# A change to a kernel

A Trainium2 kernel in raw Bass. Each change is traced through the code before it is run; then its result is given, and at the end why.

## The inputs

From the reference program:

~~~python
kernel_name = 'mk_recurrent_d1_jaxref_r2_9a3359'
_drawn_inputs = setup_inputs
def setup_inputs(seed: int=0):
    np.random.seed(seed)
    _w = jnp.asarray
    def _L0_attn_setup():
        import jax, jax.numpy as jnp
        import numpy as np
        D_MODEL = 512
        N_HEADS = 16
        D_K = D_MODEL // N_HEADS
        WINDOW = 256
        NEG_INF = -1e+30
        key = jax.random.key(seed)
        ks = jax.random.split(key, 9)
        d = D_MODEL
        scale = 0.02
        return {'x': jax.random.normal(ks[0], (1, 1024, d), dtype=jnp.float32), 'Wq': jax.random.normal(ks[1], (d, d), dtype=jnp.float32) * scale, 'bq': jax.random.normal(ks[2], (d,), dtype=jnp.float32) * scale, 'Wk': jax.random.normal(ks[3], (d, d), dtype=jnp.float32) * scale, 'bk': jax.random.normal(ks[4], (d,), dtype=jnp.float32) * scale, 'Wv': jax.random.normal(ks[5], (d, d), dtype=jnp.float32) * scale, 'bv': jax.random.normal(ks[6], (d,), dtype=jnp.float32) * scale, 'Wo': jax.random.normal(ks[7], (d, d), dtype=jnp.float32) * scale, 'bo': jax.random.normal(ks[8], (d,), dtype=jnp.float32) * scale}
    _L0_attn_in = _L0_attn_setup()
    def _L0_ffn_setup():
        import jax, jax.numpy as jnp
        import numpy as np
        MAX_VAL = 100.0
        key = jax.random.key(seed)
        k1, k2, k3 = jax.random.split(key, 3)
        B, S, D_IN, D_OUT = (4, 4096, 512, 512)
        x = jax.random.normal(k1, (B, S, D_IN), dtype=jnp.float32)
        weights = jax.random.normal(k2, (D_OUT, D_IN), dtype=jnp.float32)
        scale = jnp.ones((D_OUT,), dtype=jnp.float32)
        bias = jax.random.normal(k3, (D_OUT,), dtype=jnp.float32)
        return {'x': x, 'weights': weights, 'scale': scale, 'bias': bias}
    _L0_ffn_in = _L0_ffn_setup()
    _d = {'L0_attn_x': _L0_attn_in['x'], 'L0_attn_Wq': _L0_attn_in['Wq'], 'L0_attn_bq': _L0_attn_in['bq'], 'L0_attn_Wk': _L0_attn_in['Wk'], 'L0_attn_bk': _L0_attn_in['bk'], 'L0_attn_Wv': _L0_attn_in['Wv'], 'L0_attn_bv': _L0_attn_in['bv'], 'L0_attn_Wo': _L0_attn_in['Wo'], 'L0_attn_bo': _L0_attn_in['bo'], 'L0_ffn_weights': _L0_ffn_in['weights'], 'L0_ffn_scale': _L0_ffn_in['scale'], 'L0_ffn_bias': _L0_ffn_in['bias']}
    _x0 = _d['L0_attn_x']
    _d['L0_attn_x'] = jax.random.normal(jax.random.fold_in(jax.random.key(seed), 1), (8, 1024, 512), dtype=_x0.dtype)
    del _x0
    return _d
def setup_inputs(seed=0):
    import zlib
    import numpy as np
    out = dict(_drawn_inputs(seed))
    spreads = {'L0_ffn_scale': (1.0, 0.2)}
    factors = {'L0_attn_bq': 22.212, 'L0_attn_bk': 64.0, 'L0_ffn_bias': 3.253}
    for name, (base, spread) in spreads.items():
        noise = np.random.default_rng([zlib.crc32(name.encode()), seed]).standard_normal(out[name].shape)
        drawn = base * np.exp(spread * noise) if base else spread * noise
        out[name] = jnp.asarray(drawn.astype(out[name].dtype))
    for name, factor in factors.items():
        out[name] = (out[name] * factor).astype(out[name].dtype)
    return out
~~~

## The kernel

This version passes the check below.

~~~python
from contextlib import ExitStack
import numpy as np
import concourse.bass as bass
from concourse import mybir
P = 128
B, L, D = 8, 1024, 512
H, DK = 16, 32
NG = 4
NT = 8
NQS = 2
GN = B * NG
NU = GN * NQS
NTILE = B * NT
SW = 32.0
SQ = SW / (DK ** 0.5)
SS = 1.0 / (SW * SW)
EPS = 1e-5
MAXV = 100.0
BIGM = 32768.0
NPT = 8
NSLOT = 6
NXS = 6
NPS = 3
ALU = mybir.AluOpType
ACT = mybir.ActivationFunctionType
AX = mybir.AxisListType
F32 = mybir.dt.float32
F16 = mybir.dt.float16
I32 = mybir.dt.int32
S_TILES, S_FIRST = [], {}
T_TILES, T_FIRST, T_LAST = [], {}, {}
for _n in range(NU):
    S_FIRST[_n] = len(S_TILES)
    for _qi in range(4):
        for _part in range(_n % NQS + 1):
            _w = 512 if _part < _n % NQS else (_qi + 1) * P
            _heads = max(h for h in (1, 2, 4) if h * _w <= 512)
            S_TILES += [(_n, _qi, _part, _w, range(j, j + _heads)) for j in range(0, 4, _heads)]
    for _kb in range(4 * (_n % NQS) + 4):
        _w = 512 - max(0, P * (_kb - 4 * (_n % NQS)))
        _heads = max(h for h in (1, 2, 4) if h * _w <= 512)
        T_FIRST[_n, _kb] = len(T_TILES)
        T_TILES += [(_n, _kb, _w, range(j, j + _heads)) for j in range(0, 4, _heads)]
        T_LAST[_n, _kb] = len(T_TILES) - 1
S_FIRST[NU] = len(S_TILES)
T_FIRST[NU, 0] = len(T_TILES)
RING = [i for i, (n, kb, w, hs) in enumerate(T_TILES) if kb > 0]
ADD_P = [i for i in RING if T_TILES[i][1] < 4 * (T_TILES[i][0] % NQS) + 2]
ADD_V = [i for i in RING if T_TILES[i][1] >= 4 * (T_TILES[i][0] % NQS) + 2]
RING_AT = {i: k for k, i in enumerate(RING)}
ADD_P_AT = {i: k for k, i in enumerate(ADD_P)}
ADD_V_AT = {i: k for k, i in enumerate(ADD_V)}
ADD_P_END = [sum(1 for i in ADD_P if T_TILES[i][0] <= n) for n in range(4)]
ADD_V_END = [sum(1 for i in ADD_V if T_TILES[i][0] <= n) for n in range(4)]
def adds_p(n):
    return ADD_P_END[n % 2] + ADD_P_END[1] * (n // 2)
def adds_v(n):
    return ADD_V_END[n % 2] + ADD_V_END[1] * (n // 2)
def units(n):
    return 12 * (n // 2) + 4 * (n % 2)
SL = len(T_TILES) // GN
def at_s(i):
    m = S_TILES[i][0]
    return SL * (m // 2 - 1) + (11 if m % 2 else 0) + i - S_FIRST[m]
def at_t(i):
    return i + 0.3
def at_pv(n, kb):
    return at_t(T_LAST[n, kb]) + 1.3
def wish(kind, a, b):
    if kind == "x":
        return (-84 if b < 4 else -72) + b if a == 0 else 4 * SL * a + (-80 + b if b < 4 else -64 + b)
    if kind == "qk":
        return (-76, -72, -60, -56)[b] if a == 0 else SL * (a - 2) + (6, 13, 21, 29)[b]
    if kind == "v":
        return -37 + 4.4 * b if a == 0 else 4 * SL * a - 74 + 8.5 * b
    if kind == "f":
        return 4 * SL * (a + 1) - 14 + 10.5 * b
    if kind == "o":
        return wish("f", a, b) + 7
    if kind == "b":
        return -20
    return at_t(T_FIRST[a + 1, 0]) + 5
LEN = {"x": 0.6, "qk": 3.45, "v": 3.45, "f": 2.3, "o": 3.7, "sm": 1.2, "b": 3.0}
PJ, PJ_ORDER, PJ_INDEX = {}, [], {}
_todo = sorted((wish(k, a, b), (k, a, b)) for k, na, nb in (
    ("x", B, NT), ("qk", GN, 4), ("v", B, NT), ("f", B, NT), ("o", B, NT), ("sm", NU, 1), ("b", 1, 1))
    for a in range(na) for b in range(nb))
_free = -999.0
while _todo:
    _now = max(_free, _todo[0][0])
    _pick = next((x for x in _todo[:24] if x[0] <= _now + 0.01 and x[1][0] == "sm"), _todo[0])
    _todo.remove(_pick)
    PJ[_pick[1]] = max(_now, _pick[0])
    PJ_INDEX[_pick[1]] = len(PJ_ORDER)
    PJ_ORDER.append(_pick[1])
    _free = PJ[_pick[1]] + LEN[_pick[1][0]]
def at(kind, a, b=0):
    return PJ[kind, a, b]
def past(kind, a, b=0):
    return PJ[kind, a, b] + LEN[kind]
def at_gate(i, k):
    first = past("f", *divmod(i, NT)) + 0.5
    return first + k / 4 * min(4.5, past("o", *divmod(i, NT)) + 0.3 - first)
def at_ln(hb):
    b, h = divmod(hb, 2)
    x0 = at("x", b, 4 * h)
    return (x0 - 10, x0 - 5) if b == 0 else (x0 - 14, x0 - 6) if h == 0 else (x0 - 9, x0 - 4)
def in_time(*strands):
    heads = [[next(s, None), s] for s in strands]
    while True:
        now = min((h[0] for h in heads if h[0] is not None), default=None)
        if now is None:
            return
        for h in heads:
            if h[0] == now:
                h[0] = next(h[1], None)
                break
class Line:
    def __init__(self, eng):
        self.eng, self.met = eng, {}
    def wait_ge(self, sem, value):
        if value > self.met.get(id(sem), 0):
            self.met[id(sem)] = value
            self.eng.wait_ge(sem, value)
def build(nc, x, wqT, wkT, wvT, woT, wfT, bqk_in, bvc_in, bo_in, fsc, fbi, idf, mqk, zrow, out):
    ctx = ExitStack()
    with ctx:
        def sb(name, shape, dt):
            return ctx.enter_context(nc.sbuf_tensor(name, shape, dt))
        def pb(name, shape, dt):
            return ctx.enter_context(nc.psum_tensor(name, shape, dt))
        def sm(name):
            return ctx.enter_context(nc.semaphore(name))
        Wh = {k: sb(f"wh_{k}", [P, 4, D], F16) for k in "qkvo"}
        Wl = {k: sb(f"wl_{k}", [P, 4, D], F16) for k in "qkvo"}
        Wf = sb("wf", [P, 4, D], F16)
        xTh = [sb(f"xTh{i}", [P, 4, L], F16) for i in range(2)]
        xTl = [sb(f"xTl{i}", [P, 4, L], F16) for i in range(2)]
        QK = [sb(f"QK{i}", [P, 2, 2, 4, 512], F16) for i in range(2)]
        sg = sb("sg", [P, 4, L], F16)
        V = sb("V", [P, NSLOT, NT, P], F32)
        acc = sb("acc", [P, 2, 4, 512], F32)
        PT = sb("PT", [P, NPT, 512], F32)
        Onh = sb("Onh", [P, NSLOT, L], F16)
        Onl = sb("Onl", [P, NSLOT, L], F16)
        xs = sb("xs", [P, NXS, D], F32)
        xr = [sb(f"xr{i}", [P, D], F32) for i in range(2)]
        Y = sb("Y", [P, D], F32)
        U = [sb(f"U{i}", [P, D], F32) for i in range(2)]
        On = sb("On", [P, 512], F32)
        R = sb("R", [P, 512], F32)
        fsb = sb("fsb", [P, D], F32)
        fbb = sb("fbb", [P, D], F32)
        identf = sb("identf", [P, P], F32)
        ones = sb("ones", [P, DK], F32)
        row32 = sb("row32", [P, P], F16)
        brow = sb("brow", [P, D], F16)
        bqk0 = sb("bqk0", [P, 2, NG], F32)
        bqk = sb("bqk", [P, 2, NG], F32)
        st6 = sb("st6", [P, 4, 6], F32)
        mv = sb("mv", [P, 4, 2], F32)
        rs = sb("rs", [P, 3, 4], F32)
        ab = sb("ab", [P, 2, 2, 4], F32)
        mx = sb("mx", [P, 2, 2, 16], F32)
        a16 = sb("a16", [P, 2, 32], F16)
        aT = sb("aT", [P, 2, 32], F16)
        rc = sb("rc", [P, 16], F32)
        bvc = U[0][:, :].rearrange("p (c k) -> p c k", c=4)
        bob = U[1]
        pS = [pb(f"pS{i}", [P, 512], F32) for i in range(NPS)]
        pT = [pb(f"pT{i}", [P, 512], F32) for i in range(2)]
        pO = pb("pO", [P, 512], F32)
        pJ = [pb(f"pJ{i}", [P, 512], F32) for i in range(2)]
        s_id, s_const = sm("s_id"), sm("s_const")
        s_w = {k: sm(f"s_w{k}") for k in "qkvfo"}
        s_x = [sm(f"s_x{i}") for i in range(NXS)]
        s_r = [sm(f"s_r{i}") for i in range(2)]
        s_o = [sm(f"s_o{i}") for i in range(2)]
        s_pl = [sm(f"s_pl{h}") for h in range(2)]
        s_cd = [sm(f"s_cd{i}") for i in range(2)]
        s_wh, s_wl, s_sg, s_b, s_k = sm("s_wh"), sm("s_wl"), sm("s_sg"), sm("s_b"), sm("s_k")
        s_bp, s_br = sm("s_bp"), sm("s_br")
        s_xt, s_qk, s_vp, s_fp, s_op, s_sm = sm("s_xt"), sm("s_qk"), sm("s_vp"), sm("s_fp"), sm("s_op"), sm("s_sm")
        s_xh, s_xl, s_qh, s_ql, s_v = sm("s_xh"), sm("s_xl"), sm("s_qh"), sm("s_ql"), sm("s_v")
        s_y1, s_t1, s_rt = sm("s_y1"), sm("s_t1"), sm("s_rt")
        s_lv, s_la, s_ln = sm("s_lv"), sm("s_la"), sm("s_ln")
        s_S, s_a, s_am, s_a16, s_aT = sm("s_S"), sm("s_a"), sm("s_am"), sm("s_a16"), sm("s_aT")
        s_T, s_p, s_ap, s_av, s_pv = sm("s_T"), sm("s_p"), sm("s_ap"), sm("s_av"), sm("s_pv")
        s_or, s_rc, s_R, s_on, s_oh, s_ol = sm("s_or"), sm("s_rc"), sm("s_R"), sm("s_on"), sm("s_oh"), sm("s_ol")
        s_y2, s_y3, s_th, s_u, s_f = sm("s_y2"), sm("s_y3"), sm("s_th"), sm("s_u"), sm("s_f")
        x_view = x.rearrange("b (w t r) d -> b t w r d", w=4, t=NT)
        o_view = out.rearrange("b (w t r) d -> b t w r d", w=4, t=NT)
        wsrc = {"q": wqT, "k": wkT, "v": wvT, "f": wfT, "o": woT}
        w_split = {"q": 4, "k": 8, "v": 12, "o": 16}
        w_stage = {"q": acc[:, 0, :, :], "k": acc[:, 1, :, :], "v": PT[:, 0:4, :], "o": PT[:, 4:8, :],
                   "f": acc[:, 0, :, :]}
        N_CONST = 16 * 7
        def placed(gn, half):
            return s_pl[half], 13 * 16 * (gn + 1)
        def v_parts(b):
            g = 0
            while g < NG:
                s = (NG * b + g) % NSLOT
                n = min(NG - g, NSLOT - s)
                yield g, s, n
                g += n
        def bank(kind, a, b=0):
            return pJ[PJ_INDEX[kind, a, b] % 2]
        def taken(kind, a, b):
            return {"x": (s_xl, NT * a + b + 1), "qk": (s_ql, 4 * a + b + 1), "v": (s_v, NT * a + b + 1),
                    "f": (s_y1, NT * a + b + 1), "o": (s_t1, NT * a + b + 1), "sm": (s_rt, a + 1),
                    "b": (s_br, 1)}[kind]
        def bank_free(kind, a, b=0):
            i = PJ_INDEX[kind, a, b]
            return taken(*PJ_ORDER[i - 2]) if i > 1 else (s_id, 16)
        block = ctx.enter_context(nc.Block())
        @block.tensor
        def _(e):
            ln = Line(e)
            def product(kind, a, b, terms, sem):
                for n, (p, q) in enumerate(terms):
                    if n > 0 and n % 3 == 0:
                        yield at(kind, a, b) + LEN[kind] * n / len(terms)
                    ins = e.matmul(bank(kind, a, b)[:, :], p, q, start=n == 0, stop=n == len(terms) - 1)
                ins.then_inc(sem, 1)
            def transpose_x():
                for b in range(B):
                    for t in range(NT):
                        yield at("x", b, t)
                        i = b * NT + t
                        ln.wait_ge(s_id, 16)
                        ln.wait_ge(s_ln, i + 1)
                        ln.wait_ge(*bank_free("x", b, t))
                        for c in range(4):
                            ins = e.transpose(bank("x", b, t)[:, c * P:(c + 1) * P],
                                              xs[:, i % NXS, c * P:(c + 1) * P], identf[:, :])
                        ins.then_inc(s_xt, 1)
            def project_qk():
                for gn in range(GN):
                    for o in range(4):
                        yield at("qk", gn, o)
                        b, g = divmod(gn, NG)
                        which, half = o % 2, o // 2
                        key, d = "qk"[which], b % 2
                        cs = slice(half * 512, half * 512 + 512)
                        ln.wait_ge(s_wh, w_split[key])
                        ln.wait_ge(s_wl, w_split[key])
                        ln.wait_ge(s_xh, b * NT + 4 * half + 4)
                        ln.wait_ge(s_xl, b * NT + 4 * half + 4)
                        ln.wait_ge(*bank_free("qk", gn, o))
                        terms = []
                        for c in range(4):
                            wh, wl = Wh[key][:, c, g * P:(g + 1) * P], Wl[key][:, c, g * P:(g + 1) * P]
                            terms += [(wh, xTh[d][:, c, cs]), (wl, xTh[d][:, c, cs]), (wh, xTl[d][:, c, cs])]
                        yield from product("qk", gn, o, terms, s_qk)
            def project_v():
                for b in range(B):
                    for t in range(NT):
                        yield at("v", b, t)
                        d, ts = b % 2, slice(t * P, (t + 1) * P)
                        ln.wait_ge(s_wh, w_split["v"])
                        ln.wait_ge(s_wl, w_split["v"])
                        ln.wait_ge(s_xl, b * NT + t + 1)
                        ln.wait_ge(*bank_free("v", b, t))
                        terms = []
                        for c in range(4):
                            terms += [(xTh[d][:, c, ts], Wh["v"][:, c, :]), (xTh[d][:, c, ts], Wl["v"][:, c, :]),
                                      (xTl[d][:, c, ts], Wh["v"][:, c, :])]
                        yield from product("v", b, t, terms, s_vp)
            def project_f():
                for b in range(B):
                    for t in range(NT):
                        yield at("f", b, t)
                        d, ts = b % 2, slice(t * P, (t + 1) * P)
                        ln.wait_ge(s_sg, 2)
                        ln.wait_ge(s_xl, b * NT + t + 1)
                        ln.wait_ge(*bank_free("f", b, t))
                        terms = []
                        for c in range(4):
                            terms += [(xTh[d][:, c, ts], Wf[:, c, :]), (xTl[d][:, c, ts], Wf[:, c, :])]
                        yield from product("f", b, t, terms, s_fp)
            def project_o():
                for b in range(B):
                    for t in range(NT):
                        yield at("o", b, t)
                        ts = slice(t * P, (t + 1) * P)
                        unit = 8 * b + 6 + t // 4
                        ln.wait_ge(s_wh, w_split["o"])
                        ln.wait_ge(s_wl, w_split["o"])
                        ln.wait_ge(s_br, 3)
                        ln.wait_ge(s_oh, unit + 1)
                        ln.wait_ge(s_ol, unit + 1)
                        ln.wait_ge(*bank_free("o", b, t))
                        terms = [(row32[:, :], brow[:, :])]
                        for g in range(NG):
                            n = (NG * b + g) % NSLOT
                            terms += [(Onh[:, n, ts], Wh["o"][:, g, :]), (Onh[:, n, ts], Wl["o"][:, g, :]),
                                      (Onl[:, n, ts], Wh["o"][:, g, :])]
                        yield from product("o", b, t, terms, s_op)
            def project_bias():
                yield at("b", 0)
                ln.wait_ge(s_const, N_CONST)
                ln.wait_ge(s_w["o"], 16)
                ln.wait_ge(*bank_free("b", 0))
                yield from product("b", 0, 0, [(bvc[:, c, :], w_stage["o"][:, c, :]) for c in range(4)], s_bp)
            def row_sums():
                for n in range(NU):
                    yield at("sm", n)
                    ln.wait_ge(s_k, 3)
                    ln.wait_ge(s_ap, adds_p(n))
                    ln.wait_ge(s_av, adds_v(n))
                    ln.wait_ge(*bank_free("sm", n))
                    for j in range(4):
                        ins = e.matmul(bank("sm", n)[32 * j:32 * j + 32, :], ones[:, :], acc[:, n % 2, j, :],
                                       start=True, stop=True)
                    ins.then_inc(s_sm, 1)
            def scores():
                for i, (m, qi, part, width, heads) in enumerate(S_TILES):
                    yield at_s(i)
                    gn, qs = divmod(m, NQS)
                    q4, k4 = QK[gn % 2][:, 0, qs], QK[gn % 2][:, 1, part]
                    qc = slice(qi * P, qi * P + P)
                    for half in range(qs + 1):
                        ln.wait_ge(*placed(gn, half))
                    ln.wait_ge(s_a, i - NPS + 1)
                    for k, j in enumerate(heads):
                        base, wide = k * width, width if part < qs else width - P
                        if wide > 0:
                            ins = e.matmul(pS[i % NPS][:, base:base + wide], q4[0:96, j, qc], k4[0:96, j, 0:wide],
                                           start=True, stop=True)
                        if wide < width:
                            ins = e.matmul(pS[i % NPS][:, base + wide:base + width], q4[:, j, qc], k4[:, j, qc],
                                           start=True, stop=True)
                    ins.then_inc(s_S, 1)
            def scores_t():
                for i, (n, kb, width, heads) in enumerate(T_TILES):
                    yield at_t(i)
                    gn, qs = divmod(n, NQS)
                    slot = pT[i % 2]
                    q4, k4 = QK[gn % 2][:, 0, qs], QK[gn % 2][:, 1, kb // 4]
                    kc = slice(kb % 4 * P, kb % 4 * P + P)
                    ln.wait_ge(s_cd[n % 2], 64 * (n // 2 + 1))
                    ln.wait_ge(s_p, i - 1)
                    for k, j in enumerate(heads):
                        to, q0 = k * width, 512 - width
                        ins = None
                        if kb >= 4 * qs:
                            ins = e.matmul(slot[:, to:to + P], k4[:, j, kc], q4[:, j, q0:q0 + P],
                                           start=True, stop=True)
                            to, q0 = to + P, q0 + P
                        if q0 < 512:
                            ins = e.matmul(slot[:, to:to + 512 - q0], k4[0:97, j, kc], q4[0:97, j, q0:512],
                                           start=True, stop=True)
                    ins.then_inc(s_T, 1)
            def outputs():
                for n in range(NU):
                    gn, qs = divmod(n, NQS)
                    s, b, nkb = gn % NSLOT, gn // NG, 4 * qs + 4
                    for kb in range(nkb):
                        yield at_pv(n, kb)
                        first, last = T_FIRST[n, kb], T_LAST[n, kb]
                        width, heads = T_TILES[first][2], len(T_TILES[first][3])
                        ln.wait_ge(s_v, b * NT + kb + 1)
                        if kb == 0:
                            ln.wait_ge(s_or, n)
                        ln.wait_ge(s_p, last + 1)
                        for j in range(4):
                            i, k = first + j // heads, j % heads
                            probs = (acc[:, n % 2, j, :] if kb == 0 else
                                     PT[:, RING_AT[i] % NPT, k * width:k * width + width])
                            ins = e.matmul(pO[32 * j:32 * j + 32, 512 - width:512], V[:, s, kb, 32 * j:32 * j + 32],
                                           probs, start=kb == 0, stop=kb == nkb - 1)
                        ins.then_inc(s_pv, 1)
            in_time(scores(), scores_t(), outputs(), row_sums(), transpose_x(), project_qk(), project_v(),
                    project_f(), project_o(), project_bias())
        @block.scalar
        def _(e):
            ln = Line(e)
            def split_weights():
                for key in "qkvo":
                    for h in range(4):
                        yield {"q": -91, "k": -85, "v": -50, "o": -25}[key] + h
                        ln.wait_ge(s_w[key], 16)
                        e.activation(Wh[key][:, h, :], w_stage[key][:, h, :], ACT.Copy,
                                     scale=SQ if key == "q" else SW).then_inc(s_wh, 1)
            def layer_norm():
                for b in range(B):
                    for t in range(NT):
                        i = b * NT + t
                        hb = i // 4
                        yield at_ln(hb)[1] + 0.8 * (t % 4)
                        ln.wait_ge(s_la, 2 * hb + 2)
                        e.activation(xs[:, i % NXS, :], xs[:, i % NXS, :], ACT.Identity,
                                     scale=ab[:, hb % 2, 0, t % 4:t % 4 + 1],
                                     bias=ab[:, hb % 2, 1, t % 4:t % 4 + 1]).then_inc(s_ln, 1)
            def take_xt():
                for b in range(B):
                    for t in range(NT):
                        yield past("x", b, t) + 0.4
                        i = b * NT + t
                        if b > 1:
                            ln.wait_ge(s_fp, i - 2 * NT + 1)
                        ln.wait_ge(s_xt, i + 1)
                        e.activation(xTh[b % 2][:, :, t * P:(t + 1) * P],
                                     bank("x", b, t)[:, :].rearrange("p (c q) -> p c q", c=4),
                                     ACT.Copy).then_inc(s_xh, 1)
            def stage_qk():
                for gn in range(GN):
                    for o in range(4):
                        yield past("qk", gn, o) + 0.4
                        which, half = o % 2, o // 2
                        cs = slice(half * 512, half * 512 + 512)
                        ln.wait_ge(s_b, 2)
                        if gn > 0:
                            ln.wait_ge(*placed(gn - 1, half))
                        ln.wait_ge(s_qk, 4 * gn + o + 1)
                        e.activation(sg[:, 2 * which, cs], bank("qk", gn, o)[:, :], ACT.Identity,
                                     bias=bqk[:, which, gn % NG:gn % NG + 1]).then_inc(s_qh, 1)
            def store_v():
                for b in range(B):
                    for t in range(NT):
                        yield past("v", b, t) + 0.4
                        ln.wait_ge(s_vp, b * NT + t + 1)
                        for g, s, n in v_parts(b):
                            old = NG * b + g + n - 1 - NSLOT
                            if old >= 0:
                                ln.wait_ge(s_pv, 12 * old + 12)
                            ins = e.activation(V[:, s:s + n, t, :], bank("v", b, t)[:, g * P:(g + n) * P].rearrange(
                                "p (n q) -> p n q", n=n), ACT.Copy)
                        ins.then_inc(s_v, 1)
            def probabilities():
                for i, (n, kb, width, heads) in enumerate(T_TILES):
                    yield at_t(i) + 0.6
                    cols = width * len(heads)
                    ln.wait_ge(s_wl, 16)
                    ln.wait_ge(s_sg, 2)
                    ln.wait_ge(s_bp, 1)
                    if kb == 0:
                        to = acc[:, n % 2, heads[0], :]
                        ln.wait_ge(s_sm, n - 1)
                    else:
                        r = RING_AT[i]
                        to = PT[:, r % NPT, 0:cols]
                        if r >= NPT:
                            i0 = RING[r - NPT]
                            n0, kb0, _, _ = T_TILES[i0]
                            ln.wait_ge(s_pv, units(n0) + kb0 + 1)
                            if i0 in ADD_P_AT:
                                ln.wait_ge(s_ap, ADD_P_AT[i0] + 1)
                            else:
                                ln.wait_ge(s_av, ADD_V_AT[i0] + 1)
                    ln.wait_ge(s_T, i + 1)
                    e.activation(to, pT[i % 2][:, 0:cols], ACT.Exp, scale=SS).then_inc(s_p, 1)
            def take_outputs():
                for n in range(NU):
                    yield at_pv(n, 4 * (n % NQS) + 3) + 0.6
                    ln.wait_ge(s_oh, n)
                    ln.wait_ge(s_ol, n)
                    ln.wait_ge(s_pv, units(n + 1))
                    e.activation(On[:, :], pO[:, :], ACT.Copy).then_inc(s_or, 1)
            def high_outputs():
                for n in range(NU):
                    gn, qs = divmod(n, NQS)
                    s, cs = gn % NSLOT, slice(qs * 512, qs * 512 + 512)
                    yield past("sm", n) + 2.5
                    if gn >= NSLOT:
                        ln.wait_ge(s_op, (gn - NSLOT) // NG * NT + 4 * qs + 4)
                    ln.wait_ge(s_on, n + 1)
                    e.activation(Onh[:, s, cs], On[:, :], ACT.Copy).then_inc(s_oh, 1)
            def gates():
                for i in range(NTILE):
                    yield at_gate(i, 3)
                    ln.wait_ge(s_y3, i + 1)
                    ln.wait_ge(s_f, i - 1)
                    e.activation(U[i % 2][:, :], Y[:, :], ACT.Tanh, scale=0.5).then_inc(s_th, 1)
            in_time(probabilities(), take_outputs(), split_weights(), layer_norm(), take_xt(), stage_qk(), store_v(),
                    high_outputs(), gates())
        @block.vector
        def _(e):
            ln = Line(e)
            def constants():
                yield -110
                e.memset(ones[:, :], 1.0).then_inc(s_k, 1)
                e.memset(row32[:, :], SW).then_inc(s_k, 1)
                e.memset(a16[:, :, :], 0.0).then_inc(s_k, 1)
                yield -89
                ln.wait_ge(s_const, N_CONST)
                e.tensor_scalar(bqk[:, 0, :], bqk0[:, 0, :], SQ, None, ALU.mult).then_inc(s_b, 1)
                e.tensor_scalar(bqk[:, 1, :], bqk0[:, 1, :], SW, None, ALU.mult).then_inc(s_b, 1)
            def split_weights():
                for key in "qkvfo":
                    src = w_stage[key]
                    if key == "f":
                        yield -30
                        ln.wait_ge(s_w[key], 16)
                        e.tensor_scalar(src, src, 0.0, 2.0, ALU.is_ge, ALU.mult).then_inc(s_sg, 1)
                        ln.wait_ge(s_sg, 1)
                        e.tensor_scalar(Wf[:, :, :], src, -1.0, None, ALU.add).then_inc(s_sg, 1)
                        continue
                    for h in range(4):
                        yield {"q": -90, "k": -84, "v": -49, "o": -24}[key] + h
                        ln.wait_ge(s_wh, w_split[key] - 3 + h)
                        e.scalar_tensor_tensor(Wl[key][:, h, :], src[:, h, :], SQ if key == "q" else SW,
                                               Wh[key][:, h, :], ALU.mult, ALU.subtract).then_inc(s_wl, 1)
            def output_bias():
                yield past("b", 0) + 0.5
                ln.wait_ge(s_bp, 1)
                e.tensor_tensor(Y[:, :], bank("b", 0)[:, :], bob[:, :], ALU.add).then_inc(s_br, 1)
                ln.wait_ge(s_br, 1)
                e.tensor_scalar(brow[:, :], Y[:, :], SW, None, ALU.mult).then_inc(s_br, 1)
                ln.wait_ge(s_br, 2)
                e.scalar_tensor_tensor(brow[32:64, :], Y[32:64, :], SW, brow[32:64, :], ALU.mult,
                                       ALU.subtract).then_inc(s_br, 1)
            def layer_norm():
                v, y, z = (rs[:, k, :] for k in range(3))
                for hb in range(2 * B):
                    n = 23 * hb
                    par = hb % 2
                    for t in range(4):
                        yield at_ln(hb)[0] + 0.7 * t
                        i = 4 * hb + t
                        ln.wait_ge(s_x[i % NXS], 16 * (i // NXS + 1))
                        ln.wait_ge(s_lv, n)
                        e.bn_stats(st6[:, t, :], xs[:, i % NXS, :]).then_inc(s_lv, 1)
                        n += 1
                    yield at_ln(hb)[0] + 3
                    for t in range(4):
                        ln.wait_ge(s_lv, 23 * hb + t + 1)
                        e.bn_aggr(mv[:, t, :], st6[:, t, :]).then_inc(s_lv, 1)
                        n += 1
                    ln.wait_ge(s_lv, n)
                    e.tensor_scalar(v, mv[:, :, 1], EPS, None, ALU.add).then_inc(s_lv, 1)
                    ln.wait_ge(s_lv, n + 1)
                    e.tensor_scalar(z.bitcast(I32), v.bitcast(I32), 1, None,
                                    ALU.logical_shift_right).then_inc(s_lv, 1)
                    ln.wait_ge(s_lv, n + 2)
                    e.tensor_scalar(y.bitcast(I32), z.bitcast(I32), -1.0, 1597463007.0, ALU.mult,
                                    ALU.add).then_inc(s_lv, 1)
                    n += 3
                    for _ in range(3):
                        ln.wait_ge(s_lv, n)
                        e.tensor_tensor(z, y, y, ALU.mult).then_inc(s_lv, 1)
                        ln.wait_ge(s_lv, n + 1)
                        e.tensor_tensor(z, z, v, ALU.mult).then_inc(s_lv, 1)
                        ln.wait_ge(s_lv, n + 2)
                        e.tensor_scalar(z, z, -0.5, 1.5, ALU.mult, ALU.add).then_inc(s_lv, 1)
                        ln.wait_ge(s_lv, n + 3)
                        e.tensor_tensor(y, y, z, ALU.mult).then_inc(s_lv, 1)
                        n += 4
                    ln.wait_ge(s_lv, n)
                    if hb > 1:
                        ln.wait_ge(s_ln, 4 * (hb - 1))
                    e.tensor_copy(ab[:, par, 0, :], y).then_inc(s_la, 1)
                    e.scalar_tensor_tensor(ab[:, par, 1, :], mv[:, :, 0], -1.0, y, ALU.mult,
                                           ALU.mult).then_inc(s_la, 1)
            def take_xt():
                for b in range(B):
                    for t in range(NT):
                        yield past("x", b, t) + 0.8
                        i, ts = b * NT + t, slice(t * P, (t + 1) * P)
                        ln.wait_ge(s_xh, i + 1)
                        e.tensor_tensor(xTl[b % 2][:, :, ts], bank("x", b, t)[:, :].rearrange("p (c q) -> p c q", c=4),
                                        xTh[b % 2][:, :, ts], ALU.subtract).then_inc(s_xl, 1)
            def stage_qk():
                for gn in range(GN):
                    for o in range(4):
                        yield past("qk", gn, o) + 0.8
                        which, half = o % 2, o // 2
                        cs = slice(half * 512, half * 512 + 512)
                        ln.wait_ge(s_qh, 4 * gn + o + 1)
                        e.scalar_tensor_tensor(sg[:, 2 * which + 1, cs], bank("qk", gn, o)[:, :],
                                               bqk[:, which, gn % NG:gn % NG + 1], sg[:, 2 * which, cs], ALU.add,
                                               ALU.subtract).then_inc(s_ql, 1)
            def maxima():
                for i, (m, qi, part, width, heads) in enumerate(S_TILES):
                    yield at_s(i) + 0.8
                    par = m % 2
                    cols = width * len(heads)
                    ln.wait_ge(s_a16, m - 1)
                    ln.wait_ge(s_S, i + 1)
                    e.tensor_reduce(
                        mx[:, par, part, :].rearrange("p (j q) -> p j q", q=4)[:, heads[0]:heads[-1] + 1, qi],
                        pS[i % NPS][:, 0:cols].rearrange("p (j k) -> p j k", j=len(heads)), AX.X,
                        ALU.max).then_inc(s_a, 1)
            def shifts():
                for m in range(NU):
                    yield at_s(S_FIRST[m + 1] - 1) + 0.9
                    par = m % 2
                    ln.wait_ge(s_k, 3)
                    ln.wait_ge(s_a, S_FIRST[m + 1])
                    if m % NQS:
                        e.tensor_tensor(mx[:, par, 0, :], mx[:, par, 0, :], mx[:, par, 1, :],
                                        ALU.max).then_inc(s_am, 1)
                        ln.wait_ge(s_am, m // 2 + 1)
                    ln.wait_ge(s_aT, m - 1)
                    e.tensor_scalar(a16[:, par, 0:16], mx[:, par, 0, :], -SS, None, ALU.mult).then_inc(s_a16, 1)
                    ln.wait_ge(s_cd[par], 64 * (m // 2))
                    ln.wait_ge(s_a16, m + 1)
                    e.transpose(aT[:, par, :], a16[:, par, :]).then_inc(s_aT, 1)
            def additions():
                for k, i in enumerate(ADD_V):
                    n, kb, width, heads = T_TILES[i]
                    yield at_t(i) + 1.9
                    a = acc[:, n % 2, heads[0]:heads[-1] + 1, 512 - width:512]
                    ln.wait_ge(s_ap, adds_p(n))
                    ln.wait_ge(s_pv, units(n) + 1)
                    ln.wait_ge(s_av, k)
                    ln.wait_ge(s_p, i + 1)
                    e.tensor_tensor(a, a, PT[:, RING_AT[i] % NPT, 0:width * len(heads)].rearrange(
                        "p (j q) -> p j q", j=len(heads)), ALU.add).then_inc(s_av, 1)
            def normalise():
                for n in range(NU):
                    yield past("sm", n) + 0.5
                    ln.wait_ge(s_on, n)
                    ln.wait_ge(s_sm, n + 1)
                    e.transpose(R[:, :], bank("sm", n)[:, :]).then_inc(s_rt, 1)
                    ln.wait_ge(s_rt, n + 1)
                    e.reciprocal(rc[:, :], R[:, :].rearrange("p (a c) -> p a c", c=32)[:, :, 0]).then_inc(s_rc, 1)
                    yield past("sm", n) + 1.2
                    ln.wait_ge(s_rc, n + 1)
                    e.transpose(R[:, :].rearrange("p (a c) -> p a c", c=32), rc[:, :].rearrange(
                        "p (a c) -> p a c", c=1).broadcast_to([P, 16, 32])).then_inc(s_R, 1)
                    yield past("sm", n) + 1.9
                    ln.wait_ge(s_R, n + 1)
                    ln.wait_ge(s_or, n + 1)
                    e.tensor_tensor(On[:, :], On[:, :], R[:, :], ALU.mult).then_inc(s_on, 1)
            def gates():
                for i in range(NTILE):
                    b, t = divmod(i, NT)
                    yield at_gate(i, 0)
                    ln.wait_ge(s_const, N_CONST)
                    ln.wait_ge(s_br, 3)
                    ln.wait_ge(s_u, i)
                    ln.wait_ge(s_fp, i + 1)
                    e.tensor_tensor(Y[:, :], bank("f", b, t)[:, :], fsb[:, :], ALU.mult).then_inc(s_y1, 1)
                    yield at_gate(i, 2)
                    ln.wait_ge(s_y2, i + 1)
                    e.tensor_scalar(Y[:, :], Y[:, :], MAXV, -MAXV, ALU.min, ALU.max).then_inc(s_y3, 1)
                    yield at_gate(i, 4)
                    ln.wait_ge(s_th, i + 1)
                    e.scalar_tensor_tensor(U[i % 2][:, :], U[i % 2][:, :], 1.0, Y[:, :], ALU.add,
                                           ALU.mult).then_inc(s_u, 1)
            def results():
                for i in range(NTILE):
                    b, t = divmod(i, NT)
                    yield past("o", b, t) + 0.5
                    ln.wait_ge(s_u, i + 1)
                    ln.wait_ge(s_op, i + 1)
                    e.scalar_tensor_tensor(U[i % 2][:, :], bank("o", b, t)[:, :], 0.5 * SS, U[i % 2][:, :], ALU.mult,
                                           ALU.mult).then_inc(s_t1, 1)
            in_time(maxima(), shifts(), additions(), normalise(), constants(), split_weights(), output_bias(),
                    layer_norm(), take_xt(), stage_qk(), gates(), results())
        @block.gpsimd
        def _(e):
            ln = Line(e)
            def additions():
                for k, i in enumerate(ADD_P):
                    n, kb, width, heads = T_TILES[i]
                    yield at_t(i) + 1.7
                    a = acc[:, n % 2, heads[0]:heads[-1] + 1, 512 - width:512]
                    ln.wait_ge(s_pv, units(n) + 1)
                    ln.wait_ge(s_ap, k - 3)
                    ln.wait_ge(s_p, i + 1)
                    e.tensor_tensor(a, a, PT[:, RING_AT[i] % NPT, 0:width * len(heads)].rearrange(
                        "p (j q) -> p j q", j=len(heads)), ALU.add).then_inc(s_ap, 1)
            def low_outputs():
                for n in range(NU):
                    gn, qs = divmod(n, NQS)
                    s, cs = gn % NSLOT, slice(qs * 512, qs * 512 + 512)
                    yield past("sm", n) + 3
                    ln.wait_ge(s_oh, n + 1)
                    e.tensor_tensor(Onl[:, s, cs], On[:, :], Onh[:, s, cs], ALU.subtract).then_inc(s_ol, 1)
            def gates():
                for i in range(NTILE):
                    yield at_gate(i, 1)
                    ln.wait_ge(s_y1, i + 1)
                    e.tensor_tensor(Y[:, :], Y[:, :], fbb[:, :], ALU.add).then_inc(s_y2, 1)
            def results():
                for i in range(NTILE):
                    yield past("o", *divmod(i, NT)) + 1.2
                    ln.wait_ge(s_t1, i + 1)
                    ln.wait_ge(s_r[i % 2], 16 * (i // 2 + 1))
                    e.tensor_tensor(xr[i % 2][:, :], U[i % 2][:, :], xr[i % 2][:, :], ALU.add).then_inc(s_f, 1)
            in_time(additions(), low_outputs(), gates(), results())
        @block.sync
        def _(e):
            ln = Line(e)
            def load_x():
                for i in range(NTILE):
                    yield -119 + i if i < 4 else -100 + i if i < NXS else past("x", *divmod(i - NXS, NT)) + 0.5
                    ln.wait_ge(s_xt, i - NXS + 1)
                    e.dma_start(xs[:, i % NXS, :], x_view[i // NT, i % NT]).then_inc(s_x[i % NXS], 16)
            def load_weights():
                for key, when in (("q", -118.5), ("k", -114), ("v", -101), ("f", -70), ("o", -99)):
                    yield when
                    if key == "f":
                        ln.wait_ge(s_wl, 4)
                    e.dma_start(w_stage[key], wsrc[key]).then_inc(s_w[key], 16)
            def constants():
                yield -120
                e.dma_start(identf[:, :], idf).then_inc(s_id, 16)
                yield -113
                e.dma_start(bqk0[:, :, :], bqk_in).then_inc(s_const, 16)
                for i in range(2):
                    e.dma_start(QK[i][96:128, :, :, :, :], mqk).then_inc(s_const, 16)
                for t, v in ((fsb, fsc), (fbb, fbi)):
                    e.dma_start(t[:, :], v.rearrange("(a d) -> a d", a=1).broadcast_to([P, D])).then_inc(s_const, 16)
                e.dma_start(bvc[:, :, :], bvc_in).then_inc(s_const, 16)
                e.dma_start(bob[:, :], bo_in).then_inc(s_const, 16)
            def place_qk():
                for gn in range(GN):
                    for half in range(2):
                        free = (2 * (gn - 2) + 1, 4) if half == 0 else (2 * (gn - 1), 0)
                        when = past("qk", gn, 2 * half + 1) + 1.6
                        yield max(when, at_t(T_FIRST[free]) + 1) if gn > 1 else when
                        dst, cs = QK[gn % 2], slice(512 * half, 512 * half + 512)
                        ln.wait_ge(s_const, N_CONST)
                        if gn > 1:
                            ln.wait_ge(s_T, T_FIRST[free])
                        ln.wait_ge(s_qh, 4 * gn + 2 * half + 2)
                        ln.wait_ge(s_ql, 4 * gn + 2 * half + 2)
                        for r, parts in enumerate((slice(0, 3, 2), slice(1, 3), slice(0, 4, 3))):
                            for j in range(4):
                                e.dma_start(dst[32 * r:32 * r + 32, :, half, j, :],
                                            sg[32 * j:32 * j + 32, parts, cs]).then_inc(s_pl[half], 16)
                        e.dma_start(dst[96:97, 0, half, :, :], zrow).then_inc(s_pl[half], 16)
            def shift_rows():
                for m in range(NU):
                    yield at_s(S_FIRST[m + 1] - 1) + 1.5
                    gn, qs = divmod(m, NQS)
                    ln.wait_ge(s_aT, m + 1)
                    row = QK[gn % 2][96:97, 0, qs, :, :].rearrange("p j (q w r) -> p w (j q) r", w=4, r=32)
                    for w in range(4):
                        e.dma_start(row[:, w], aT[32 * w:32 * w + 16, m % 2, :]).then_inc(s_cd[m % 2], 16)
            def reload_x():
                for i in range(NTILE):
                    yield max(at("f", *divmod(i, NT)), past("o", *divmod(i - 2, NT)) + 3 if i > 1 else -99)
                    ln.wait_ge(s_o[i % 2], 16 * (i // 2))
                    e.dma_start(xr[i % 2][:, :], x_view[i // NT, i % NT]).then_inc(s_r[i % 2], 16)
            def results():
                for i in range(NTILE):
                    yield past("o", *divmod(i, NT)) + 2.5
                    ln.wait_ge(s_f, i + 1)
                    e.dma_start(o_view[i // NT, i % NT], xr[i % 2][:, :]).then_inc(s_o[i % 2], 16)
            in_time(constants(), load_x(), load_weights(), place_qk(), shift_rows(), reload_x(), results())
            e.wait_ge(s_o[0], 16 * NTILE // 2)
            e.wait_ge(s_o[1], 16 * NTILE // 2)
def kernel(L0_attn_x, L0_attn_Wq, L0_attn_bq, L0_attn_Wk, L0_attn_bk, L0_attn_Wv, L0_attn_bv, L0_attn_Wo,
           L0_attn_bo, L0_ffn_weights, L0_ffn_scale, L0_ffn_bias):
    import concourse.bacc as bacc
    from concourse.bass_utils import run_bass_kernel_spmd
    def wt(w):
        return np.ascontiguousarray(np.asarray(w).T.reshape(4, P, D).transpose(1, 0, 2))
    r = np.arange(L) % 32
    c = np.arange(31)
    mq = np.zeros((32, L), np.float16)
    mk = np.zeros((32, L), np.float16)
    mq[1:] = np.where(c[:, None] == r[None, :], BIGM, 0.0)
    mk[1:] = np.where(c[:, None] < r[None, :], -BIGM, 0.0)
    mk[0] = SW * SW
    mqk = np.ascontiguousarray(np.stack([np.broadcast_to(m.reshape(32, 2, 1, 512), (32, 2, 4, 512)) for m in (mq, mk)], 1))
    bvc = np.zeros((P, 4, P), np.float32)
    bvc[:, :, 0] = bvc[:, :, 32] = np.asarray(L0_attn_bv).reshape(4, P).T
    bo = np.zeros((P, D), np.float32)
    bo[0] = bo[32] = np.asarray(L0_attn_bo)
    named = {
        "x": np.ascontiguousarray(L0_attn_x),
        "wqT": wt(L0_attn_Wq), "wkT": wt(L0_attn_Wk), "wvT": wt(L0_attn_Wv), "woT": wt(L0_attn_Wo),
        "wfT": wt(L0_ffn_weights),
        "bqk": np.ascontiguousarray(np.stack([np.asarray(v).reshape(NG, P).T for v in (L0_attn_bq, L0_attn_bk)], 1)),
        "bvc": bvc, "bo": bo,
        "fsc": np.ascontiguousarray(L0_ffn_scale), "fbi": np.ascontiguousarray(L0_ffn_bias),
        "idf": np.eye(P, dtype=np.float32),
        "mqk": mqk, "zrow": np.zeros((1, 4, 512), np.float16),
    }
    nc = bacc.Bacc("TRN2", target_bir_lowering=False, num_devices=1, dynamic_dma_scratch_size=1024)
    arrays, args = {}, []
    for name, a in named.items():
        arrays[f"in_{name}"] = a
        args.append(nc.dram_tensor(f"in_{name}", a.shape, mybir.dt.from_np(a.dtype), kind="ExternalInput").ap())
    out = nc.dram_tensor("out_0", (B, L, D), F32, kind="ExternalOutput").ap()
    build(nc, *args, out)
    res = run_bass_kernel_spmd(nc, [arrays], core_ids=[0])
    return res.results[0]["out_0"]
~~~

## The check

Each version is built for the chip and then run in the instruction-level simulator with its race detector on. The run must end, and the outputs must be finite and agree with the reference within bounds. A version can fail by a data race, a semaphore race, a deadlock, NaN or inf, wrong values, a read of memory that it has not written, or a refusal by the build. The simulator fills memory that was never written with NaN and refuses most reads of bytes that still belong to an earlier tile.

## Change 1, to the kernel above

~~~diff
--- before.py
+++ after.py
@@ -74,7 +74,7 @@
     if kind == "v":
         return -37 + 4.4 * b if a == 0 else 4 * SL * a - 74 + 8.5 * b
     if kind == "f":
-        return 4 * SL * (a + 1) - 14 + 10.5 * b
+        return 4 * SL * (a + 1) - 18 + 9.5 * b
     if kind == "o":
         return wish("f", a, b) + 7
     if kind == "b":
@@ -104,7 +104,7 @@
 def at_ln(hb):
     b, h = divmod(hb, 2)
     x0 = at("x", b, 4 * h)
-    return (x0 - 10, x0 - 5) if b == 0 else (x0 - 14, x0 - 6) if h == 0 else (x0 - 9, x0 - 4)
+    return (x0 - 10, x0 - 5) if b == 0 else (x0 - 98, x0 - 80) if h == 0 else (x0 - 9, x0 - 4)
 def in_time(*strands):
     heads = [[next(s, None), s] for s in strands]
     while True:
@@ -462,7 +462,7 @@
                 for n in range(NU):
                     gn, qs = divmod(n, NQS)
                     s, cs = gn % NSLOT, slice(qs * 512, qs * 512 + 512)
-                    yield past("sm", n) + 2.5
+                    yield past("sm", n) + 3
                     if gn >= NSLOT:
                         ln.wait_ge(s_op, (gn - NSLOT) // NG * NT + 4 * qs + 4)
                     ln.wait_ge(s_on, n + 1)
@@ -620,10 +620,6 @@
                     ln.wait_ge(s_rc, n + 1)
                     e.transpose(R[:, :].rearrange("p (a c) -> p a c", c=32), rc[:, :].rearrange(
                         "p (a c) -> p a c", c=1).broadcast_to([P, 16, 32])).then_inc(s_R, 1)
-                    yield past("sm", n) + 1.9
-                    ln.wait_ge(s_R, n + 1)
-                    ln.wait_ge(s_or, n + 1)
-                    e.tensor_tensor(On[:, :], On[:, :], R[:, :], ALU.mult).then_inc(s_on, 1)
             def gates():
                 for i in range(NTILE):
                     b, t = divmod(i, NT)
@@ -633,9 +629,6 @@
                     ln.wait_ge(s_u, i)
                     ln.wait_ge(s_fp, i + 1)
                     e.tensor_tensor(Y[:, :], bank("f", b, t)[:, :], fsb[:, :], ALU.mult).then_inc(s_y1, 1)
-                    yield at_gate(i, 2)
-                    ln.wait_ge(s_y2, i + 1)
-                    e.tensor_scalar(Y[:, :], Y[:, :], MAXV, -MAXV, ALU.min, ALU.max).then_inc(s_y3, 1)
                     yield at_gate(i, 4)
                     ln.wait_ge(s_th, i + 1)
                     e.scalar_tensor_tensor(U[i % 2][:, :], U[i % 2][:, :], 1.0, Y[:, :], ALU.add,
@@ -663,11 +656,15 @@
                     ln.wait_ge(s_p, i + 1)
                     e.tensor_tensor(a, a, PT[:, RING_AT[i] % NPT, 0:width * len(heads)].rearrange(
                         "p (j q) -> p j q", j=len(heads)), ALU.add).then_inc(s_ap, 1)
-            def low_outputs():
+            def normalise():
                 for n in range(NU):
                     gn, qs = divmod(n, NQS)
                     s, cs = gn % NSLOT, slice(qs * 512, qs * 512 + 512)
-                    yield past("sm", n) + 3
+                    yield past("sm", n) + 1.9
+                    ln.wait_ge(s_R, n + 1)
+                    ln.wait_ge(s_or, n + 1)
+                    e.tensor_tensor(On[:, :], On[:, :], R[:, :], ALU.mult).then_inc(s_on, 1)
+                    yield past("sm", n) + 4
                     ln.wait_ge(s_oh, n + 1)
                     e.tensor_tensor(Onl[:, s, cs], On[:, :], Onh[:, s, cs], ALU.subtract).then_inc(s_ol, 1)
             def gates():
@@ -675,13 +672,15 @@
                     yield at_gate(i, 1)
                     ln.wait_ge(s_y1, i + 1)
                     e.tensor_tensor(Y[:, :], Y[:, :], fbb[:, :], ALU.add).then_inc(s_y2, 1)
+                    ln.wait_ge(s_y2, i + 1)
+                    e.tensor_scalar(Y[:, :], Y[:, :], MAXV, -MAXV, ALU.min, ALU.max).then_inc(s_y3, 1)
             def results():
                 for i in range(NTILE):
                     yield past("o", *divmod(i, NT)) + 1.2
                     ln.wait_ge(s_t1, i + 1)
                     ln.wait_ge(s_r[i % 2], 16 * (i // 2 + 1))
                     e.tensor_tensor(xr[i % 2][:, :], U[i % 2][:, :], xr[i % 2][:, :], ALU.add).then_inc(s_f, 1)
-            in_time(additions(), low_outputs(), gates(), results())
+            in_time(additions(), normalise(), gates(), results())
         @block.sync
         def _(e):
             ln = Line(e)
~~~

### Trace

1. Hunks, in order.
   - `wish("f")` becomes `4*SL*(a+1) - 18 + 9.5*b`. It moves f and, through it, o in `PJ`, which sets the pJ bank order and every `at`/`past`.
   - `at_ln` for h == 0, b > 0 moves to x0-98 and x0-80 (xs, st6, mv, rs, ab).
   - Scalar `high_outputs` moves from `past("sm", n) + 2.5` to `+ 3` (On, Onh, s_oh).
   - The On*R multiply leaves vector for gpsimd `normalise` (waits s_R, s_or; increments s_on). The Onl subtract moves to +4.
   - The Y clamp moves to gpsimd after a wait on s_y2 and increments s_y3.

2. Does the moved multiply lose an ordering on R or On? Vector rewrites R only after `ln.wait_ge(s_on, n)`, so gpsimd's read for n-1 is done. rc is covered too, because s_on follows s_R. Scalar reads On after s_on. Gpsimd reads it again after `s_oh, n + 1`, which follows s_on. All operands are SBUF, legal for gpsimd. The data ordering closes there.

3. Y: vector writes it (s_y1), gpsimd adds (s_y2), waits for s_y2, clamps (s_y3), scalar reads after s_y3, vector reads after s_th. The next overwrite waits for `s_u, i`. Closed.

4. Early layer norm: SL = 11 + 27 = 38, 4*SL = 152. For b = 1, x0 = 72, so the times are -26 and -8. Tiles 8..11 use slots 2..5, and their loads need s_xt up to 6, from transposes near -67. ab is guarded by `s_ln, 4*(hb-1)`. Nothing is stranded.

5. Can scalar's strand order still be satisfied? `take_outputs(n+1)` waits for `s_oh, n+1`, and only `high_outputs(n)` on the same queue raises s_oh that far. So `past("sm", n) + 3` has to precede `at_pv(n+1, last) + 0.6`. For odd n the next unit has 11 tiles: with T0 = T_FIRST[n+1,0], take_outputs is at T0 + 10 + 0.3 + 1.3 + 0.6 = T0 + 12.2. The wish of sm is T0 + 5.3. The order holds only if sm starts before about T0 + 8.0, a delay below 2.7.

6. `PJ` is run by hand around A = 1, with times relative to 152. Wishes: qk every 38 at +6, 13, 21, 29; v at -74 + 8.5b; f at -18 + 9.5b; o at -11 + 9.5b. v4 ends at -36.55, then idle. sm -32.7 ends -31.5; qk -28.05; v5 -24.6; qk -21.15; sm -19.95; v6 -16.5.

7. From there, no idle time. End times: f0 -14.2, qk(-17) -10.75, v7 -7.3, o0 -3.6, qk(-9) -0.15, f1 2.15, o1 5.85, sm(5.3) 7.05, f2 9.35, qk(6) 12.8, o2 16.5, sm(16.3) 17.7, f3 20.0, qk(13) 23.45, o3 27.15, f4 29.45, qk(21) 32.9, o4 36.6, qk(29) 40.05, f5 42.35. The next sm wishes 43.3, above 42.35 + 0.01, so the priority pick skips it and o5 (wish 36.5) runs to 46.05. Check by sum: six f 13.8, six o 22.2, six qk 20.7, one v 3.45, two sm 2.4 give 62.55, and -16.5 + 62.55 = 46.05.

8. This sm is n = 9 (T0 = 190 absolute). It starts at 198.05 and `past` is 199.25. `high_outputs(9)` is at 202.25. `take_outputs(10)` has T_LAST = 200, so it is at 202.2. The gap of 0.05 exceeds rounding error. `in_time` therefore emits take_outputs(10) first.

9. At run time scalar stands at `wait_ge(s_oh, 10)`. s_oh has had 9 increments, n = 0..8. The tenth is high_outputs(9), behind that wait in the same in-order queue. `Line` cannot elide the wait, since the largest value met before was 9. The old offset 2.5 would give 201.75 even with this table, so the move to +3 puts the strand on the wrong side.

10. Remaining place: gpsimd's low_outputs(9) at 203.25 also follows take_outputs(10) nominally, but on another queue; additions before it need probabilities up to i = 201, at 201.9, ahead of the stuck wait. No separate cycle shows there.

11. Weighing: the moved arithmetic is ordered and legal. The emission order in scalar's stream is fixed at build and independent of timing, so the self-wait at unit 10 is certain. A hang is the forecast, ahead of any output comparison.

Verdict before the run: it deadlocks (chance of passing: 4 in 100).

### Result

The version deadlocked.

~~~text
DeadlockException: Deadlock detected!
simulate(): machine quiescent with 30 timeline(s) still parked — deadlock:
  core 0 I-14527: parked on SemWait { wait: SyncWait { sync_type: semaphore, id: 159, ant_name: Some("s_oh"), wait_mode: sem_ge_imm, wait_value: Some(10), wait_reg: None }, receive_overhead_ns: 4 }
  core 0 I-19785: parked on SemWait { wait: SyncWait { sync_type: semaphore, id: 136, ant_name: Some("s_qh"), wait_mode: sem_ge_imm, wait_value: Some(29), wait_reg: None }, receive_overhead_ns: 7 }
  core 0 I-24775: parked on SemWait { wait: SyncWait { sync_type: semaphore, id: 159, ant_name: Some("s_oh"), wait_mode: sem_ge_imm, wait_value: Some(10), wait_reg: None }, receive_overhead_ns: 35 }
  core 0 I-2563: parked on SemWait { wait: SyncWait { sync_type: semaphore, id: 151, ant_name: Some("s_p"), wait_mode: sem_ge_imm, wait_value: Some(203), wait_reg: None }, receive_overhead_ns: 29 }
[cut]
~~~

## Trying a fix

Steps 8 and 9 found it: s_oh at 10 is scalar's take_outputs(10), queued before high_outputs(9), and gpsimd's Onl subtract for unit 9. Scalar stops after probability 201, so s_p 203 (scores_t tile 204) and s_qh 29 (gn 7) starve. Only the +3 offset is at fault.

~~~diff
--- before.py
+++ after.py
@@ -463,5 +463,5 @@
                     gn, qs = divmod(n, NQS)
                     s, cs = gn % NSLOT, slice(qs * 512, qs * 512 + 512)
-                    yield past("sm", n) + 3
+                    yield past("sm", n) + 2.5
                     if gn >= NSLOT:
                         ln.wait_ge(s_op, (gn - NSLOT) // NG * NT + 4 * qs + 4)
~~~

high_outputs(9) moves to 201.75, ahead of take_outputs(10) at 202.2. Later batches repeat this row-sum delay of 2.75, below the new limit of 3.2; the other odd units are delayed less. Gpsimd's multiply at 201.15 precedes it. Before Onl at 203.25, gpsimd also emits a gate at 203.175, whose inputs need no later scalar work. A queue cycle hidden elsewhere by the moved f and layer norm remains the main risk. Chance of passing: 88 in 100.

The patched version passed the check.

The run confirms that 2.5 in scalar's `high_outputs` lets the program end with right values; no run was made on a chip. It cures the fault and gives up that offset's move of 0.5; the rest of the change stays. "Only the +3 offset is at fault" is too strong: the new `f` wish supplies the 2.75 delay. The margin, 201.75 against 202.2, still rests on modelled times, and no wait secures it.

## Why change 1 failed

`in_time` fixes the scalar queue's order at build time, so high_outputs(n) has to be emitted before take_outputs(n+1). Before the change the modelled times kept it so; the new `f` wishes and the offset of 3 together broke it for unit 9, and no semaphore enforces that order.

A chip would hang too: the code's wait and increment share one queue, and the Trainium skill's page "PSUM — Partial Sum Buffer" says ScalarE queues are strict FIFO.

The trace in hindsight. The forecast of a deadlock was right. Steps 5 to 9 decided it, and they hold on a recount. Step 9 also gave 201.75 for the old offset, and the patched version, which uses it with the new wishes, passed. One detail, in step 10, is false, and it does not touch the verdict: it says that gpsimd's additions ahead of the Onl subtract for unit 9 need probabilities up to i = 201, but tile 201 has kb = 0 and no addition; the last gpsimd addition there is for i = 197. The runs agree with the thin gap of 0.05, though none of them printed the table.

To carry over. When modelled times fix the order of strands on one in-order queue, and a time offset or wish changes, recompute for the worst unit whether any wait is emitted before the same queue's increment that meets it.
